# A change to a kernel

A Trainium2 kernel in raw Bass. Each change is traced through the code before it is run; then its result is given, and at the end why.

## The inputs

From the reference program:

~~~python
kernel_name = 'mk_hybrid_d2_jaxref_r8_68a1e7'
~~~

The reference program's inputs, by name, type and shape:

~~~text
L0_attn_a_x: float32 [2, 512, 256]
L0_attn_a_Wq: float32 [256, 2048]
L0_attn_a_Wk: float32 [256, 2048]
L0_attn_a_Wv: float32 [256, 2048]
L0_attn_a_Wo: float32 [2048, 256]
L0_attn_a_betas: float32 [1, 16, 1, 128]
L0_attn_b_Wq: float32 [256, 2048]
L0_attn_b_bq: float32 [2048]
L0_attn_b_Wk: float32 [256, 2048]
L0_attn_b_bk: float32 [2048]
L0_attn_b_Wv: float32 [256, 2048]
L0_attn_b_bv: float32 [2048]
L0_attn_b_Wo: float32 [2048, 256]
L0_attn_b_bo: float32 [256]
L0_ffn_gate_w: float32 [8, 256]
L0_ffn_shared_gate_w: float32 [1, 256]
L0_ffn_shared_gate_up_w: float32 [1408, 256]
L0_ffn_shared_down_w: float32 [256, 704]
L0_ffn_w13: float32 [8, 352, 256]
L0_ffn_w2: float32 [8, 256, 176]
L1_attn_a_Wq: float32 [256, 256]
L1_attn_a_bq: float32 [256]
L1_attn_a_Wk: float32 [64, 256]
L1_attn_a_bk: float32 [64]
L1_attn_a_Wv: float32 [64, 256]
L1_attn_a_bv: float32 [64]
L1_attn_a_Wo: float32 [256, 256]
L1_attn_a_bo: float32 [256]
L1_attn_b_Wq: float32 [256, 256]
L1_attn_b_Wk: float32 [256, 64]
L1_attn_b_Wv: float32 [256, 64]
L1_attn_b_Wout: float32 [256, 256]
L1_ffn_gate_w: float32 [8, 256]
L1_ffn_w1: float32 [8, 256, 352]
L1_ffn_w2: float32 [8, 176, 256]
L1_ffn_sw1: float32 [176, 256]
L1_ffn_sw2: float32 [176, 256]
L1_ffn_sw3: float32 [256, 176]
~~~

## The kernel

This version passes the check below. Parts that the changes do not touch are left out, as marked.

~~~python
from contextlib import ExitStack
import concourse.bass as bass
from concourse import mybir
ALU = mybir.AluOpType
ACT = mybir.ActivationFunctionType
AX = mybir.AxisListType
F32 = mybir.dt.float32
F32R = mybir.dt.float32r
BF16 = mybir.dt.bfloat16
U32 = mybir.dt.uint32
I32 = mybir.dt.int32
P = 128
B, S, D = 2, 512, 256
TOK = B * S
NT = TOK // P
TB = S // P
DC = D // P
HALF = 512
NHALF = TOK // HALF
LN_EPS = 1e-5
NEG = -1e30
N_EXP, TOP_K, INTER = 8, 2, 176
# ... lines 23 to 25 left out
TILES = (TOK * TOP_K + N_EXP * (P - 1)) // P
SH_GATE, SH_UP, SH_DOWN = 0, DC * P, 2 * DC * P
# ... lines 28 to 35 stand in the diff
    return ap.unsqueeze(len(ap.shape)).broadcast_to([*ap.shape, n])
def signals(n):
# ... lines 38 to 40 left out
        self.engine, self.sem, self.n = engine, sem, 0
# ... lines 42 to 61 left out
class Norm:
    def __init__(self, nc, ctx, sem, name, res, banks, xn=None):
        sb = lambda what, shape: ctx.enter_context(nc.sbuf_tensor(f"{name}_{what}", shape, F32))
        self.res, self.banks = res, banks
        self.stats, self.moments = sb("stats", [P, NT, 6]), sb("moments", [P, NT, 2])
        self.var, self.power, self.rstd = sb("var", [P, NT]), sb("power", [P, NT]), sb("rstd", [P, NT])
        self.xn = sb("xn", [P, NT, D]) if xn is None else xn
        self.stats_done, self.moments_done = sem("ln_stats_done"), sem("ln_moments_done")
        self.pool_step, self.rstd_done = sem("ln_pool_step"), sem("ln_rstd_done")
        self.normed, self.turned = sem("ln_normed"), sem("ln_turned")
# ... lines 72 to 110 left out
    def tensor(self, pe):
        for k in range(NHALF * DC):
            h, c = divmod(k, DC)
            pe.wait_ge(self.normed, (h + 1) * TB)
# ... lines 115 to 118 left out
    def scalar(self, act):
        for k in range(NHALF * DC):
            h, c = divmod(k, DC)
            act.wait_ge(self.turned, k + 1)
            act.activation(self.res.xh[:, c, h * HALF:(h + 1) * HALF], self.banks[k],
# ... lines 124 to 144 stand in the diff
        logits_t = sb("logits_t", [P, TOK])
        logits, shifted = sb("logits", [P, NT, GATES]), sb("shifted", [P, NT, N_EXP])
        probs, row_max, row_sum = sb("probs", [P, NT, N_EXP]), sb("row_max", [P, NT]), sb("row_sum", [P, NT])
        gate_exp = sb("gate_exp", [P, NT])
        top8, at8 = sb("top8", [P, NT, 8]), sb("at8", [P, NT, 8], U32)
        at_f = sb("at_f", [P, NT, TOP_K])
        hit = sb("hit", [P, TOP_K, NT, N_EXP])
        hits = sb("hits", [P, NT, N_EXP], BF16)
        token_w = sb("token_w", [P, NT, TOP_K])
        full = sb("full", [P, N_EXP], I32)
        tiles = sb("tiles", [P, N_EXP])
# ... lines 156 to 192 stand in the diff
        block = ctx.enter_context(nc.Block())
# ... lines 194 to 237 stand in the diff
                at = slice(half * HALF, (half + 1) * HALF)
                for c in range(DC):
                    w = slice(column + c * P, column + (c + 1) * P)
# ... lines 241 to 264 stand in the diff
                          start=True, stop=False, skip_group_check=True)
                for t in range(NT):
                    later = NT - t
                    last = pe.matmul(rank_bank[:, (t + 1) * N_EXP:(NT + 1) * N_EXP], ones[:],
# ... lines 269 to 274 stand in the diff
                pe.wait_ge(norm.lo_done, norm.ready(half))
                at = slice(half * HALF, (half + 1) * HALF)
# ... lines 277 to 280 left out
            pe.wait_ge(logits_copied, NHALF)
            for t in range(NT):
# ... lines 283 to 306 stand in the diff
                last.then_inc(xt_ready, 1)
            def expert_up(i):
                pe.wait_ge(xe_done, i + 1)
# ... lines 310 to 316 stand in the diff
                    last = pe.matmul(u_bank[i % 2][:, 0:2 * INTER], xe[:, i % 2, x], expert_of(P, i, w),
                                     start=c == 0, stop=c == DC - 1, skip_group_check=True)
                last.then_inc(u_ready, 1)
            def turn_h(i):
                pe.wait_ge(h_e_done, i + 1)
                if i >= 2:
                    pe.wait_ge(he_done, i - 1)
                else:
                    pe.wait_ge(acc_read, i + 1)
# ... lines 326 to 329 left out
            def expert_down(i):
                pe.wait_ge(he_done, i + 1)
# ... lines 332 to 356 left out
            for i in range(TILES):
# ... lines 358 to 361 left out
                    expert_up(i + 2)
# ... lines 363 to 379 stand in the diff
                               ACT.Copy).then_inc(logits_copied, 1)
            act.wait_ge(shifted_done, 1)
# ... lines 382 to 404 stand in the diff
                act.activation(xe[:, i % 2, :], xt_bank[i % 2][:, 0:D], ACT.Copy).then_inc(xe_done, 1)
            def silu_of(i):
                act.wait_ge(u_ready, i + 1)
# ... lines 408 to 414 stand in the diff
                act.activation(he[0:IHALF, i % 2, :], ht_bank[i % 2][0:IHALF, 0:D], ACT.Copy).then_inc(he_done, 1)
            def y_out(i):
                act.wait_ge(y_ready, i + 1)
# ... lines 418 to 453 stand in the diff
            dve.tensor_tensor(shifted[:], logits[:, :, 0:N_EXP], spread(row_max[:], N_EXP),
                              ALU.subtract).then_inc(shifted_done, 1)
            dve.wait_ge(exp_done, 2 if owner_is_gated else 1)
# ... lines 457 to 465 left out
            then(dve.tensor_copy(at_f[:], at8[:, :, 0:TOP_K]))
            for k in range(TOP_K):
# ... lines 468 to 473 stand in the diff
                then(dve.reciprocal(row_sum[:], row_sum[:]))
                then(dve.tensor_tensor(token_w[:], top8[:, :, 0:TOP_K], spread(row_sum[:], TOP_K), ALU.mult))
            else:
                then(dve.tensor_copy(token_w[:], top8[:, :, 0:TOP_K]))
# ... lines 478 to 544 stand in the diff
GROUPS = HEADS // GROUP
# ... lines 546 to 549 left out
def wide_stage(nc, name, res, t):
    scale = 1.0 / DH ** 0.5
    with ExitStack() as ctx:
        sem = ctx.enter_context(Semaphores(nc, name))
        sb = lambda what, shape, dt=F32: ctx.enter_context(nc.sbuf_tensor(f"{name}_{what}", shape, dt))
        banks = [ctx.enter_context(nc.psum_tensor(f"{name}_bank{i}", [P, HALF], F32)) for i in range(8)]
        acc, s_bank, t_bank, o_bank, fill_bank = banks[:2], banks[2:4], banks[4:6], banks[6], banks[7]
        ring = (*s_bank, *t_bank)
        norm = Norm(nc, ctx, sem, f"{name}_ln", res, [b[:] for b in ring])
        scratch = sb("scratch", [P, 2 * TB, HALF])
# ... lines 560 to 583 left out
        bo_added, acc_read = sem("bo_added"), sem("acc_read")
# ... lines 585 to 600 left out
        def fills_of_step(i, b, h, more):
# ... lines 602 to 605 left out
            mine = [(i + b, 1 - b, kind, f) for kind, f in fills[n * h:n * (h + 1)]]
# ... lines 607 to 660 left out
            def fill(i, b, kind, f, bank):
                both = lambda c, at: (res.xh[:, c, at], res.xl[:, c, at])
                if kind == "k":
                    if f == 0:
                        pe.wait_ge(w_split[0], i + 1)
                    for c in range(DC):
                        last = product(pe, bank[:], weights(0, c, f * DH, DH), both(c, slice(b * S, (b + 1) * S)),
                                       c == 0, c == DC - 1)
                    last.then_inc(k_ready, 1)
                if kind == "q":
                    for j in range(2):
                        sub = slice((2 * f + j) * DH, (2 * f + j + 1) * DH)
                        for c in range(DC):
                            both_batches = tuple(x[:, c, :].rearrange("p (b n) -> p b n", b=B)[:, :, bass.ds(i * P, P)]
                                                 for x in (res.xh, res.xl))
                            last = product(pe, bank[:, j * B * P:(j + 1) * B * P], (wq_hi[:, c, sub], wq_lo[:, c, sub]),
                                           both_batches, j == 0 and c == 0, c == DC - 1)
                    last.then_inc(q_ready, 1)
                if kind == "v":
                    if f == 0:
                        pe.wait_ge(w_split[1], i + 1)
                    for c in range(DC):
                        last = product(pe, bank[:], both(c, slice(b * S + f * P, b * S + (f + 1) * P)),
                                       weights(1, c, 0, WIDE), c == 0, c == DC - 1)
                    last.then_inc(v_ready, 1)
# ... lines 686 to 908 left out
SLOT = P // KV_HEADS
# ... lines 910 to 914 left out
        sem = ctx.enter_context(Semaphores(nc, name))
        sb = lambda what, shape, dt=F32: ctx.enter_context(nc.sbuf_tensor(f"{name}_{what}", shape, dt))
        banks = [ctx.enter_context(nc.psum_tensor(f"{name}_bank{i}", [P, HALF], F32)) for i in range(8)]
        acc, s_bank, t_bank, o_bank = banks[:2], banks[2:5], banks[5:7], banks[7]
        norm = Norm(nc, ctx, sem, f"{name}_ln", res, [b[:] for b in banks[2:6]])
# ... lines 920 to 942 left out
        o_ready, o_hi_done, o_lo_done, out_done, acc_read = (
            sem("o_ready"), sem("o_hi_done"), sem("o_lo_done"), sem("out_done"), sem("acc_read"))
# ... lines 945 to 1210 left out
        sem = ctx.enter_context(Semaphores(nc, name))
        sb = lambda what, shape, dt=F32: ctx.enter_context(nc.sbuf_tensor(f"{name}_{what}", shape, dt))
        banks = [ctx.enter_context(nc.psum_tensor(f"{name}_bank{i}", [P, HALF], F32)) for i in range(8)]
        acc, s_bank, o_bank, sum_bank = banks[:2], banks[2:6], banks[6], banks[7]
        v_bank = (*acc, o_bank, s_bank[2])
        norm = Norm(nc, ctx, sem, f"{name}_ln", res, [b[:] for b in s_bank])
# ... lines 1217 to 1222 left out
        ones = sb("ones", [P, 2])
        raw = sb("raw", [P, 2, S])
# ... lines 1225 to 1250 left out
        o_hi_done, o_lo_done, out_done, acc_read = sem("o_hi_done"), sem("o_lo_done"), sem("out_done"), sem("acc_read")
# ... lines 1252 to 1335 left out
            def spread(b, a, bank):
                if 2 * b + a:
                    pe.wait_ge(rms_applied, 2 * b + a)
                for j in range(TB):
                    last = pe.matmul(bank[:, j * P:(j + 1) * P], rms[:, a, b * TB + j:b * TB + j + 1].broadcast_to([P, P]),
                                     res.ident[:], start=j == 0, stop=True, skip_group_check=True)
                last.then_inc(rms_spread, 1)
# ... lines 1343 to 1537 left out
SEG = 64
# ... lines 1539 to 1544 left out
def recurrent_stage(nc, name, res, t):
    scale = 1.0 / DH ** 0.5
    with ExitStack() as ctx:
        sem = ctx.enter_context(Semaphores(nc, name))
        sb = lambda what, shape, dt=F32: ctx.enter_context(nc.sbuf_tensor(f"{name}_{what}", shape, dt))
        memory_bank = [ctx.enter_context(nc.psum_tensor(f"{name}_memory{b}", [P, 2, HALF], F32)) for b in range(B)]
        work = [ctx.enter_context(nc.psum_tensor(f"{name}_work{i}", [P, HALF], F32)) for i in range(4)]
# ... lines 1552 to 1554 left out
        norm = Norm(nc, ctx, sem, f"{name}_ln", res, [w[:] for w in work],
                    read_nat[:].rearrange("p a b n -> p (a b n)")[:, 0:NT * D].rearrange("p (t d) -> p t d", d=D))
# ... lines 1557 to 1574 left out
        x_reloaded, x_stored, x_back = sem("x_reloaded"), sem("x_stored"), sem("x_back")
# ... lines 1576 to 1590 left out
        O_SLOT = (0, 1, 2, 0)
        o_part = [(t["wa_o"][i:i + 1], O_SLOT[i], 1 + i // 3) for i in range(o_parts)]
        in_slot = (3, 2, 2)
# ... lines 1594 to 1601 left out
        JOBS = [(kind, m) for m in range(CHAINS) for kind in ("v", "q", "turn")]
# ... lines 1603 to 1703 left out
            def fill(G, m, slot, bank, ready):
                b, h = divmod(m, GROUP)
                for c in range(DC):
                    w = slice(c * WIDE + h * DH, c * WIDE + (h + 1) * DH)
                    last = product(pe, bank[:], (w_hi[:, slot, w], w_lo[:, slot, w]),
                                   (res.xh[:, c, batch(b)], res.xl[:, c, batch(b)]), c == 0, c == DC - 1)
                last.then_inc(ready, 1)
# ... lines 1711 to 1909 left out
        def _(dve):
# ... lines 1911 to 1972 left out
            def mix(G, m):
                dve.wait_ge(read_turned, CHAINS * G + m + 1)
                dve.wait_ge(dot_done, signals(CHAINS * G + m + 1))
                halves = lambda ap: ap.rearrange("p (j s n) -> p j s n", s=2, n=SEG)
# ... lines 1977 to 2035 left out
class Residual:
    def __init__(self, nc, ctx):
        sb = lambda what, shape, dt=F32: ctx.enter_context(nc.sbuf_tensor(what, shape, dt))
# ... lines 2039 to 2042 left out
        self.causal = sb("causal", [P, P], BF16)
# ... lines 2044 to 2051 stand in the diff
        block = ctx.enter_context(nc.Block())
        @block.sync
        def _(sp):
# ... lines 2055 to 2063 stand in the diff
            dve.memset(res.zeros[:], 0.0).then_inc(made, 1)
            dve.wait_ge(loaded, 48)
            dve.tensor_copy(res.ident_bf[:], res.ident[:]).then_inc(made, 1)
        @block.gpsimd
        def _(pool):
            pool.wait_ge(made, 1)
            pool.memset(res.causal[:], 0.0).then_inc(made, 1)
            pool.memset(res.zero[:], 0.0).then_inc(made, 1)
            pool.wait_ge(made, 4)
            pool.affine_select(out=res.causal[:], in_=res.causal[:], compare_op=ALU.is_ge, fill=NEG,
                               base=0, pattern=[[-1, P]], channel_multiplier=1).then_inc(made, 1)
            pool.wait_ge(made, 5)
def store_stage(nc, res, out):
    with ExitStack() as ctx:
        stored = ctx.enter_context(nc.semaphore("stored"))
# ... lines 2079 to 2083 left out
STAGES = ['L0_attn_a', 'L0_ffn', 'L0_attn_b', 'L0_ffn', 'L1_attn_a', 'L1_ffn', 'L1_attn_b', 'L1_ffn']
def build_program(nc, t, out, stages=STAGES):
# ... lines 2086 to 2093 stand in the diff
                recurrent_stage(nc, name, res, t)
            if kind == "L0_ffn":
# ... lines 2096 to 2107 left out
    whole = np.zeros((n, P, SH_COLS), np.float32)
    for k in range(n):
        at = slice(k * P, min((k + 1) * P, len(gate)))
# ... lines 2111 to 2117 left out
    whole = np.zeros((N_EXP, P, EXP_COLS), np.float32)
# ... lines 2119 to 2125 left out
    at = 0
# ... lines 2127 to 2130 left out
def routing_layout(np):
    experts, some = np.arange(N_EXP), np.arange(P)
    earlier = (some[:, None] < some[None, :]).astype(np.float32)
# ... lines 2134 to 2141 stand in the diff
    return whole.reshape(*a.shape[:-2], P)
def gqa_layout(np, wq, wk, wv, wo):
# ... lines 2144 to 2193 left out
    half = HD // 2
# ... lines 2195 to 2213 left out
~~~

## The check

Each version is built for the chip and then run in the instruction-level simulator with its race detector on. The run must end, and the outputs must be finite and agree with the reference within bounds. A version can fail by a data race, a semaphore race, a deadlock, NaN or inf, wrong values, a read of memory that it has not written, or a refusal by the build. The simulator fills memory that was never written with NaN and refuses most reads of bytes that still belong to an earlier tile.

## Change 1, to the kernel above

~~~diff
--- before.py
+++ after.py
@@ -28,8 +28,15 @@
 SH_COLS = SH_DOWN + D
 EXP_DOWN = 2 * DC * INTER
 EXP_COLS = EXP_DOWN + 2 * D
-XG_GROUP, XG_RING, Y_RING = 4, 16, 4
-XG_LOADS = -(-TILES // XG_GROUP)
+ROWS = TOP_K * NT
+XG_RING, Y_RING = 8, 4
+AT_ORDER = P
+AT_OWNER = AT_ORDER + 2 * N_EXP * N_EXP
+AT_SLOT = AT_OWNER + TILES * N_EXP
+AT_TILE = AT_SLOT + P
+AT_BLOCK = AT_TILE + TILES
+AT_PART = AT_BLOCK + ROWS
+TABLE_COLS = AT_PART + 2
 def f32(ap):
     return ap.bitcast(F32)
 def spread(ap, n):
@@ -124,21 +131,25 @@
                            ACT.Copy).then_inc(self.hi_done, 1)
 def ffn_stage(nc, name, res, shared, experts, gate_w, routing, scratch, owner_is_gated, renormalise):
     n_shared = shared.shape[0]
-    rows_in, rows_out = scratch
+    n_first = n_shared if n_shared < 4 else n_shared - 2
+    x_rows, y_rows = scratch
     with ExitStack() as ctx:
         sem = ctx.enter_context(Semaphores(nc, name))
         sb = lambda what, shape, dt=F32: ctx.enter_context(nc.sbuf_tensor(f"{name}_{what}", shape, dt))
         banks = [ctx.enter_context(nc.psum_tensor(f"{name}_bank{i}", [P, HALF], F32)) for i in range(8)]
         acc, gate_bank, up_bank = banks[:4], (banks[4], banks[6]), (banks[5], banks[7])
-        logit_bank, token_bank, rank_bank = banks[0:2], banks[2], banks[3]
+        logit_bank, token_bank, rank_bank, list_bank = banks[0:2], banks[2], banks[3], banks[0]
         xt_bank, u_bank, ht_bank, y_bank = (banks[4], banks[7]), banks[5:7], banks[0:2], banks[2:4]
         norm = Norm(nc, ctx, sem, f"{name}_ln", res, [b[:] for b in banks[4:8]])
-        raw = sb("raw", [P, 2, SH_COLS])
+        raw = sb("raw", [P, 3, SH_COLS])
         w_hi, w_lo = sb("w_hi", [P, 3, SH_COLS], F32R), sb("w_lo", [P, 3, SH_COLS], F32R)
         e = sb("expert_w", [P, N_EXP, EXP_COLS])
-        tables = sb("routing", [P, P + 2 * N_EXP * N_EXP + TILES * N_EXP])
-        order = tables[:, P:P + 2 * N_EXP * N_EXP].rearrange("p (a e f) -> p a e f", a=2, e=N_EXP)
-        tile_iota = tables[:, P + 2 * N_EXP * N_EXP:].rearrange("p (i e) -> p i e", e=N_EXP)
+        tables = sb("routing", [P, TABLE_COLS])
+        order = tables[:, AT_ORDER:AT_OWNER].rearrange("p (a e f) -> p a e f", a=2, e=N_EXP)
+        tile_of_expert = tables[:, AT_OWNER:AT_SLOT].rearrange("p (i e) -> p i e", e=N_EXP)
+        slot_iota, tile_iota = tables[:, AT_SLOT:AT_TILE], tables[:, AT_TILE:AT_BLOCK]
+        block_id, partition = tables[:, AT_BLOCK:AT_PART], tables[:, AT_PART:AT_PART + 1]
+        spare_row = tables[:, AT_PART + 1:AT_PART + 2]
         earlier, ones = sb("earlier", [P, P], BF16), sb("ones", [P, P], BF16)
         gate_raw = sb("gate_raw", [P, DC, P])
         gate_hi, gate_lo = sb("gate_hi", [P, DC, P], F32R), sb("gate_lo", [P, DC, P], F32R)
@@ -156,37 +167,42 @@
         before = sb("before", [P, 2, N_EXP, N_EXP])
         base, upto = sb("base", [P, N_EXP]), sb("upto", [P, N_EXP])
         slot, mine = sb("slot", [P, NT, N_EXP]), sb("mine", [P, TOP_K, NT, N_EXP])
-        position_f, position = sb("position_f", [P, TOP_K, NT]), sb("position", [P, TOP_K, NT], U32)
+        position = sb("position", [P, ROWS])
+        in_tile_int, in_tile, in_slot = sb("in_tile_int", [P, ROWS], I32), sb("in_tile", [P, ROWS]), sb("in_slot", [P, ROWS])
+        slot_hit = sb("slot_hit", [P, ROWS, P], BF16)
+        tile_hit = sb("tile_hit", [P, ROWS, 3, TILES], BF16)
+        row, spare = sb("row", [P, TILES]), sb("spare", [P, TILES])
+        to_row, from_row = sb("to_row", [P, TILES], I32), sb("from_row", [P, TILES], I32)
         passed, owner_f = sb("passed", [P, TILES, N_EXP]), sb("owner_f", [P, TILES])
         owner = sb("owner", [P, TILES], I32)
         silu, h_full = sb("silu", [P, NHALF, HALF]), sb("h_full", [P, NHALF, HALF])
         h_hi, h_lo = sb("h_hi", [P, 2, TOK], F32R), sb("h_lo", [P, 2, TOK], F32R)
         xg = sb("xg", [P, XG_RING, D])
-        yg = xg[:].rearrange("p (t k) d -> p t k d", k=TOP_K)
+        yg = sb("yg", [P, TOP_K, NT, D])
         xe = sb("xe", [P, 2, D])
         silu_e, h_e = sb("silu_e", [P, 2, INTER]), sb("h_e", [P, 2, INTER])
         he = sb("he", [P, 2, 2 * P])
         y = sb("y", [P, Y_RING, D])
-        raw_loaded = [sem("raw_loaded0"), sem("raw_loaded1")]
+        raw_loaded = [sem(f"raw_loaded{i}") for i in range(3)]
         raw_hi_done, raw_lo_done = sem("raw_hi_done"), sem("raw_lo_done")
         w_used = sem("w_used")
-        tables_loaded, ones_made = sem("tables_loaded"), sem("ones_made")
+        tables_loaded, earlier_made = sem("tables_loaded"), sem("earlier_made")
         gate_loaded, gate_hi_done, gate_split = sem("gate_loaded"), sem("gate_hi_done"), sem("gate_split")
         logits_ready, logits_copied, logits_back = sem("logits_ready"), sem("logits_copied"), sem("logits_back")
         shifted_done, exp_done, step = sem("shifted_done"), sem("exp_done"), sem("vector_step")
-        hits_done, ranked = sem("hits_done"), sem("ranked")
-        position_done, owner_done = sem("position_done"), sem("owner_done")
-        scattered = sem("scattered")
+        hits_done, ranked, slot_hit_done, listed = sem("hits_done"), sem("ranked"), sem("slot_hit_done"), sem("listed")
+        rows_known, owner_done = sem("rows_known"), sem("owner_done")
+        x_stored = sem("x_stored")
         gate_ready, up_ready = sem("gate_ready"), sem("up_ready")
         silu_done, h_done, h_hi_done, h_lo_done = sem("silu_done"), sem("h_done"), sem("h_hi_done"), sem("h_lo_done")
         acc_read = sem("acc_read")
-        xg_loaded = [sem(f"xg_loaded{g}") for g in range(XG_LOADS)]
+        xg_loaded = [sem(f"xg_loaded{r}") for r in range(XG_RING)]
         xt_ready, xe_done, e_loaded = sem("xt_ready"), sem("xe_done"), sem("expert_w_loaded")
         u_ready, silu_e_done, h_e_done = sem("u_ready"), sem("silu_e_done"), sem("h_e_done")
         ht_ready, he_done = sem("ht_ready"), sem("he_done")
         y_ready, y_done = sem("y_ready"), sem("y_done")
         y_stored = [sem(f"y_stored{r}") for r in range(Y_RING)]
-        y_back = [sem(f"y_back{t}") for t in range(NT)]
+        y_back = [sem(f"y_back{t}") for t in range(NT // 2)]
         at_once = min(3, n_shared)
         def halves(n):
             return w_hi[:, n % 3, :], w_lo[:, n % 3, :]
@@ -194,44 +210,48 @@
         @block.sync
         def _(sp):
             sp.dma_start(gate_raw[:], gate_w).then_inc(gate_loaded, 16)
-            sp.dma_start(tables[:], routing).then_inc(tables_loaded, 16)
             for n in range(n_shared):
-                if n >= 2:
-                    sp.wait_ge(raw_lo_done, n - 1)
-                sp.dma_start(raw[:, n % 2, :], shared[n]).then_inc(raw_loaded[n % 2], 16)
+                if n >= 3:
+                    sp.wait_ge(raw_lo_done, n - 2)
+                sp.dma_start(raw[:, n % 3, :], shared[n]).then_inc(raw_loaded[n % 3], 16)
+                if n == 0:
+                    sp.dma_start(tables[:], routing).then_inc(tables_loaded, 16)
                 if n == at_once - 1:
                     for one in range(N_EXP):
                         sp.dma_start(e[:, one, :], experts[one]).then_inc(e_loaded, 16)
-            for i in range(TILES):
-                sp.wait_ge(y_done, i + 1)
-                sp.dma_start(rows_out[i * P:(i + 1) * P, :], y[:, i % Y_RING, :]).then_inc(y_stored[i % Y_RING], 16)
+            for r in range(Y_RING):
+                sp.wait_ge(y_stored[r], 16 * len(range(r, TILES, Y_RING)))
+            rows = y_rows[0:ROWS * P, :].rearrange("(k t p) d -> p k t d", k=TOP_K, p=P)
+            for n in range(NT // 2):
+                for k in range(TOP_K):
+                    sp.dma_start(yg[:, k, 2 * n:2 * n + 2, :], rows[:, k, 2 * n:2 * n + 2, :]).then_inc(y_back[n], 16)
         @block.gpsimd
         def _(pool):
             norm.gpsimd(pool)
-            pool.wait_ge(res.rows_cleared, 16)
-            pool.wait_ge(norm.normed, NT)
-            pool.wait_ge(position_done, 1)
-            for t in range(NT):
-                for k in range(TOP_K):
-                    pool.indirect_dma_start(
-                        out=rows_in[:, :], out_offset=bass.IndirectOffsetOnAxis(ap=position[:, k, t:t + 1], axis=0),
-                        in_=norm.xn[:, t, :], in_offset=None).then_inc(scattered, 16)
-            pool.wait_ge(scattered, 16 * NT * TOP_K)
-            for g in range(XG_LOADS):
-                first, last = g * XG_GROUP, min((g + 1) * XG_GROUP, TILES)
-                if first >= XG_RING:
-                    pool.wait_ge(xt_ready, last - XG_RING)
-                at = first % XG_RING
-                pool.dma_start(xg[:, at:at + last - first, :],
-                               rows_in[first * P:last * P, :].rearrange("(i p) d -> p i d", p=P)).then_inc(xg_loaded[g], 16)
-            for r in range(Y_RING):
-                pool.wait_ge(y_stored[r], 16 * len(range(r, TILES, Y_RING)))
-            pool.wait_ge(xt_ready, TILES)
-            for t in range(NT):
-                for k in range(TOP_K):
-                    pool.indirect_dma_start(
-                        out=yg[:, t, k, :], out_offset=None, in_=rows_out[:, :],
-                        in_offset=bass.IndirectOffsetOnAxis(ap=position[:, k, t:t + 1], axis=0)).then_inc(y_back[t], 16)
+            for h in range(NHALF):
+                pool.wait_ge(norm.normed, (h + 1) * TB)
+                pool.dma_start(x_rows[h * HALF:(h + 1) * HALF, :].rearrange("(t p) d -> p t d", p=P),
+                               norm.xn[:, h * TB:(h + 1) * TB, :]).then_inc(x_stored, 16)
+            def gather(i):
+                if i >= XG_RING:
+                    pool.wait_ge(xt_ready, i - XG_RING + 1)
+                pool.indirect_dma_start(
+                    out=xg[:, i % XG_RING, :], out_offset=None, in_=x_rows[:, :],
+                    in_offset=bass.IndirectOffsetOnAxis(ap=from_row[:, i:i + 1].bitcast(U32), axis=0)
+                ).then_inc(xg_loaded[i % XG_RING], 16)
+            def scatter(i):
+                pool.wait_ge(y_done, i + 1)
+                pool.indirect_dma_start(
+                    out=y_rows[:, :], out_offset=bass.IndirectOffsetOnAxis(ap=to_row[:, i:i + 1].bitcast(U32), axis=0),
+                    in_=y[:, i % Y_RING, :], in_offset=None).then_inc(y_stored[i % Y_RING], 16)
+            pool.wait_ge(x_stored, 16 * NHALF)
+            pool.wait_ge(rows_known, 1)
+            for i in range(XG_RING):
+                gather(i)
+            for i in range(TILES):
+                scatter(i)
+                if i + XG_RING < TILES:
+                    gather(i + XG_RING)
         @block.tensor
         def _(pe):
             def fill(bank, column, n, half):
@@ -241,24 +261,26 @@
                     last = product(pe, bank[:], (w_hi[:, n % 3, w], w_lo[:, n % 3, w]),
                                    (res.xh[:, c, at], res.xl[:, c, at]), c == 0, c == DC - 1)
                 return last
-            def up(n):
+            def up(n, half):
                 pe.wait_ge(raw_lo_done, n + 1)
-                for half in range(NHALF):
-                    if n:
-                        pe.wait_ge(silu_done, 2 * n + half - 1)
-                    fill(gate_bank[half], SH_GATE, n, half).then_inc(gate_ready, 1)
-                    if n:
-                        pe.wait_ge(h_done, 2 * n + half - 1)
-                    fill(up_bank[half], SH_UP, n, half).then_inc(up_ready, 1)
-            def down(n):
+                if n:
+                    pe.wait_ge(silu_done, 2 * n + half - 1)
+                fill(gate_bank[half], SH_GATE, n, half).then_inc(gate_ready, 1)
+                if n:
+                    pe.wait_ge(h_done, 2 * n + half - 1)
+                fill(up_bank[half], SH_UP, n, half).then_inc(up_ready, 1)
+            def down(n, last_of_run):
                 pe.wait_ge(h_lo_done, 2 * n + 2)
                 for t in range(NT):
                     at = slice(t * P, (t + 1) * P)
                     last = product(pe, acc[t // 2][:, t % 2 * D:(t % 2 + 1) * D],
                                    (h_hi[:, n % 2, at], h_lo[:, n % 2, at]),
                                    (w_hi[:, n % 3, SH_DOWN:SH_DOWN + D], w_lo[:, n % 3, SH_DOWN:SH_DOWN + D]),
-                                   False, n == n_shared - 1)
+                                   False, last_of_run)
                 last.then_inc(w_used, 1)
+            def clear_acc():
+                for bank in acc:
+                    pe.matmul(bank[:], res.zeros[:, 0:P], res.zeros[:], start=True, stop=False, skip_group_check=True)
             def rank():
                 pe.wait_ge(hits_done, 1)
                 pe.matmul(rank_bank[:, 0:NT * N_EXP], earlier[:], hits[:].rearrange("p t e -> p (t e)"),
@@ -269,6 +291,14 @@
                                      hits[:, t:t + 1, :].broadcast_to([P, later, N_EXP]),
                                      start=False, stop=t == NT - 1, skip_group_check=True)
                 last.then_inc(ranked, 1)
+            def list_rows():
+                for h in range(2):
+                    pe.wait_ge(slot_hit_done, h + 1)
+                    for j in range(h * ROWS // 2, (h + 1) * ROWS // 2):
+                        last = pe.matmul(list_bank[:, 0:3 * TILES], slot_hit[:, j, :],
+                                         tile_hit[:, j, :, :].rearrange("p a i -> p (a i)"),
+                                         start=j == 0, stop=j == ROWS - 1, skip_group_check=True)
+                last.then_inc(listed, 1)
             norm.tensor(pe)
             pe.wait_ge(gate_split, 1)
             for half in range(NHALF):
@@ -283,24 +313,27 @@
                 last = pe.matmul(token_bank[:, t * 16:(t + 1) * 16], logits_t[:, t * P:(t + 1) * P], res.ident[:, 0:16],
                                  start=True, stop=True, skip_group_check=True)
             last.then_inc(logits_back, 1)
-            up(0)
+            pe.wait_ge(earlier_made, 2)
+            up(0, 0)
             rank()
-            up(1)
-            pe.wait_ge(position_done, 1)
-            for bank in acc:
-                pe.matmul(bank[:], res.zeros[:, 0:P], res.zeros[:], start=True, stop=False, skip_group_check=True)
-            down(0)
-            for n in range(2, n_shared):
-                up(n)
-                down(n - 1)
-            down(n_shared - 1)
+            up(0, 1)
+            up(1, 0)
+            up(1, 1)
+            list_rows()
+            pe.wait_ge(rows_known, 1)
+            clear_acc()
+            down(0, False)
+            for n in range(2, n_first):
+                up(n, 0)
+                up(n, 1)
+                down(n - 1, False)
+            down(n_first - 1, True)
             def turn_x(i):
-                if i % XG_GROUP == 0:
-                    pe.wait_ge(xg_loaded[i // XG_GROUP], 16)
+                pe.wait_ge(xg_loaded[i % XG_RING], 16 * (i // XG_RING) + 16)
                 if i >= 2:
                     pe.wait_ge(xe_done, i - 1)
                 else:
-                    pe.wait_ge(h_done, 2 * n_shared)
+                    pe.wait_ge(h_done, 2 * n_first)
                 for c in range(DC):
                     last = pe.transpose(xt_bank[i % 2][:, c * P:(c + 1) * P],
                                         xg[:, i % XG_RING, c * P:(c + 1) * P], res.ident[:])
@@ -310,7 +343,7 @@
                 if i >= 2:
                     pe.wait_ge(h_e_done, i - 1)
                 else:
-                    pe.wait_ge(h_done, 2 * n_shared)
+                    pe.wait_ge(h_done, 2 * n_first)
                 for c in range(DC):
                     x = slice(c * P, (c + 1) * P)
                     w = slice(c * 2 * INTER, (c + 1) * 2 * INTER)
@@ -363,17 +396,32 @@
                 expert_down(i)
                 if i + 1 < TILES:
                     turn_h(i + 1)
+            if n_first < n_shared:
+                pe.wait_ge(xe_done, TILES)
+                pe.wait_ge(h_e_done, TILES)
+                up(n_first, 0)
+                up(n_first, 1)
+                pe.wait_ge(he_done, TILES)
+                pe.wait_ge(y_done, TILES)
+                clear_acc()
+                for n in range(n_first + 1, n_shared):
+                    up(n, 0)
+                    up(n, 1)
+                    down(n - 1, False)
+                down(n_shared - 1, True)
         @block.scalar
         def _(act):
             def high(n):
                 if n >= 3:
                     act.wait_ge(w_used, n - 2)
-                act.wait_ge(raw_loaded[n % 2], 16 * (n // 2) + 16)
-                act.activation(halves(n)[0], raw[:, n % 2, :], ACT.Copy).then_inc(raw_hi_done, 1)
+                act.wait_ge(raw_loaded[n % 3], 16 * (n // 3) + 16)
+                act.activation(halves(n)[0], raw[:, n % 3, :], ACT.Copy).then_inc(raw_hi_done, 1)
             act.wait_ge(gate_loaded, 16)
             act.activation(gate_hi[:], gate_raw[:], ACT.Copy).then_inc(gate_hi_done, 1)
             high(0)
             norm.scalar(act)
+            for n in range(1, at_once):
+                high(n)
             for half in range(NHALF):
                 act.wait_ge(logits_ready, half + 1)
                 act.activation(logits_t[:, half * HALF:(half + 1) * HALF], logit_bank[half][:],
@@ -382,23 +430,23 @@
             act.activation(probs[:], shifted[:], ACT.Exp).then_inc(exp_done, 1)
             if owner_is_gated:
                 act.activation(gate_exp[:], logits[:, :, N_EXP], ACT.Exp, scale=-1.0).then_inc(exp_done, 1)
-            for n in range(1, at_once):
-                high(n)
-            for n in range(n_shared):
-                for half in range(NHALF):
-                    act.wait_ge(gate_ready, 2 * n + half + 1)
-                    if n:
-                        act.wait_ge(h_done, 2 * n + half - 1)
-                    act.activation(silu[:, half, :], gate_bank[half][:], ACT.Silu).then_inc(silu_done, 1)
-                if n >= 2:
-                    act.wait_ge(w_used, n - 1)
-                for half in range(NHALF):
-                    act.wait_ge(h_done, 2 * n + half + 1)
-                    act.activation(h_hi[:, n % 2, half * HALF:(half + 1) * HALF], h_full[:, half, :],
-                                   ACT.Copy).then_inc(h_hi_done, 1)
-                if 1 <= n and n + 2 < n_shared:
-                    high(n + 2)
-            def x_high(i):
+            def shared_run(some):
+                for n in some:
+                    for half in range(NHALF):
+                        act.wait_ge(gate_ready, 2 * n + half + 1)
+                        if n:
+                            act.wait_ge(h_done, 2 * n + half - 1)
+                        act.activation(silu[:, half, :], gate_bank[half][:], ACT.Silu).then_inc(silu_done, 1)
+                    if n >= 2:
+                        act.wait_ge(w_used, n - 1)
+                    for half in range(NHALF):
+                        act.wait_ge(h_done, 2 * n + half + 1)
+                        act.activation(h_hi[:, n % 2, half * HALF:(half + 1) * HALF], h_full[:, half, :],
+                                       ACT.Copy).then_inc(h_hi_done, 1)
+                    if 1 <= n and n + 2 < n_shared:
+                        high(n + 2)
+            shared_run(range(n_first))
+            def x_out(i):
                 act.wait_ge(xt_ready, i + 1)
                 if i >= 2:
                     act.wait_ge(u_ready, i - 1)
@@ -408,7 +456,7 @@
                 if i >= 2:
                     act.wait_ge(h_e_done, i - 1)
                 act.activation(silu_e[:, i % 2, :], u_bank[i % 2][:, 0:INTER], ACT.Silu).then_inc(silu_e_done, 1)
-            def h_high(i):
+            def h_out(i):
                 act.wait_ge(ht_ready, i + 1)
                 if i >= 2:
                     act.wait_ge(y_ready, i - 1)
@@ -418,36 +466,52 @@
                 if i >= Y_RING:
                     act.wait_ge(y_stored[i % Y_RING], 16 * (i // Y_RING))
                 act.activation(y[:, i % Y_RING, :], y_bank[i % 2][:, 0:D], ACT.Copy).then_inc(y_done, 1)
-            x_high(0)
-            x_high(1)
+            x_out(0)
+            x_out(1)
             silu_of(0)
-            x_high(2)
+            x_out(2)
             silu_of(1)
-            h_high(0)
+            h_out(0)
             for i in range(TILES):
                 if i + 3 < TILES:
-                    x_high(i + 3)
+                    x_out(i + 3)
                 if i + 2 < TILES:
                     silu_of(i + 2)
                 y_out(i)
                 if i + 1 < TILES:
-                    h_high(i + 1)
+                    h_out(i + 1)
+            shared_run(range(n_first, n_shared))
         @block.vector
         def _(dve):
             then = Chain(dve, step)
             def low(n):
                 hi, lo = halves(n)
                 dve.wait_ge(raw_hi_done, n + 1)
-                dve.tensor_tensor(lo, raw[:, n % 2, :], f32(hi), ALU.subtract).then_inc(raw_lo_done, 1)
-            dve.memset(ones[:], 1.0)
+                dve.tensor_tensor(lo, raw[:, n % 3, :], f32(hi), ALU.subtract).then_inc(raw_lo_done, 1)
+            def h_of(n, half):
+                dve.wait_ge(silu_done, 2 * n + half + 1)
+                dve.wait_ge(up_ready, 2 * n + half + 1)
+                if n:
+                    dve.wait_ge(h_hi_done, 2 * n + half - 1)
+                    dve.wait_ge(h_lo_done, 2 * n + half - 1)
+                dve.tensor_tensor(h_full[:, half, :], up_bank[half][:], silu[:, half, :], ALU.mult).then_inc(h_done, 1)
+            def h_low(n, half):
+                at = slice(half * HALF, (half + 1) * HALF)
+                dve.wait_ge(h_hi_done, 2 * n + half + 1)
+                dve.wait_ge(h_done, 2 * n + half + 1)
+                dve.tensor_tensor(h_lo[:, n % 2, at], h_full[:, half, :], f32(h_hi[:, n % 2, at]),
+                                  ALU.subtract).then_inc(h_lo_done, 1)
+            dve.memset(ones[:], 1.0).then_inc(earlier_made, 1)
             norm.statistics(dve)
-            dve.wait_ge(tables_loaded, 16)
-            dve.tensor_copy(earlier[:], tables[:, 0:P])
             dve.wait_ge(gate_hi_done, 1)
             dve.tensor_tensor(gate_lo[:], gate_raw[:], f32(gate_hi[:]), ALU.subtract).then_inc(gate_split, 1)
             norm.normalise(dve)
             low(0)
             norm.low_parts(dve)
+            for n in range(1, at_once):
+                low(n)
+            dve.wait_ge(tables_loaded, 16)
+            dve.tensor_copy(earlier[:], tables[:, 0:P]).then_inc(earlier_made, 1)
             dve.wait_ge(logits_back, 1)
             then(dve.tensor_copy(logits[:], token_bank[:, 0:NT * 16].rearrange("p (t g) -> p t g", g=16)[:, :, 0:GATES]))
             then(dve.tensor_reduce(row_max[:], logits[:, :, 0:N_EXP], AX.X, ALU.max))
@@ -468,6 +532,66 @@
                 last = dve.tensor_tensor(hit[:, k, :, :], res.iota[:], spread(at_f[:, :, k], N_EXP), ALU.is_equal)
             then(last)
             dve.tensor_tensor(hits[:], hit[:, 0, :, :], hit[:, 1, :, :], ALU.add).then_inc(hits_done, 1)
+            h_of(0, 0)
+            dve.wait_ge(ranked, 1)
+            then(dve.tensor_scalar(full[:], rank_bank[:, NT * N_EXP:(NT + 1) * N_EXP], float(P - 1), None,
+                                   ALU.add))
+            then(dve.tensor_scalar(full[:], full[:], 7, None, ALU.logical_shift_right))
+            then(dve.tensor_copy(tiles[:], full[:]))
+            then(dve.tensor_tensor(before[:], order, tiles[:].unsqueeze(1).unsqueeze(1).broadcast_to([P, 2, N_EXP, N_EXP]),
+                                   ALU.mult))
+            then(dve.tensor_reduce(base[:], before[:, 0, :, :], AX.X, ALU.add))
+            then(dve.tensor_tensor(slot[:], rank_bank[:, 0:NT * N_EXP].rearrange("p (t e) -> p t e", e=N_EXP),
+                                   base[:].unsqueeze(1).broadcast_to([P, NT, N_EXP]), ALU.add))
+            then(dve.tensor_tensor(mine[:], hit[:], slot[:].unsqueeze(1).broadcast_to([P, TOP_K, NT, N_EXP]), ALU.mult))
+            then(dve.tensor_reduce(position[:].rearrange("p (k t) -> p k t", k=TOP_K), mine[:], AX.X, ALU.add))
+            then(dve.tensor_copy(in_tile_int[:], position[:]))
+            then(dve.tensor_scalar(in_tile_int[:], in_tile_int[:], 7, None, ALU.logical_shift_right))
+            then(dve.tensor_copy(in_tile[:], in_tile_int[:]))
+            dve.scalar_tensor_tensor(in_slot[:], in_tile[:], -float(P), position[:], ALU.mult, ALU.add)
+            then(dve.tensor_tensor(tile_hit[:, :, 2, :], tile_iota.unsqueeze(1).broadcast_to([P, ROWS, TILES]),
+                                   spread(in_tile[:], TILES), ALU.is_equal))
+            dve.tensor_tensor(tile_hit[:, :, 0, :], tile_hit[:, :, 2, :], spread(block_id, TILES), ALU.mult)
+            then(dve.tensor_scalar(tile_hit[:, :, 1, :], tile_hit[:, :, 2, :], partition, None, ALU.mult))
+            for h in range(2):
+                some = slice(h * ROWS // 2, (h + 1) * ROWS // 2)
+                dve.tensor_tensor(slot_hit[:, some, :], slot_iota.unsqueeze(1).broadcast_to([P, ROWS // 2, P]),
+                                  spread(in_slot[:, some], P), ALU.is_equal).then_inc(slot_hit_done, 1)
+            h_of(0, 1)
+            h_low(0, 0)
+            dve.wait_ge(listed, 1)
+            found = list_bank[:, 0:3 * TILES].rearrange("p (a i) -> p a i", a=3)
+            then(dve.tensor_scalar(row[:], found[:, 0, :], float(P), None, ALU.mult))
+            then(dve.tensor_tensor(row[:], row[:], found[:, 1, :], ALU.add))
+            then(dve.tensor_scalar(spare[:], found[:, 2, :], partition, None, ALU.mult))
+            then(dve.tensor_tensor(row[:], row[:], spare[:], ALU.subtract))
+            then(dve.tensor_scalar(to_row[:], row[:], spare_row, None, ALU.add))
+            dve.tensor_scalar(from_row[:], to_row[:], TOK - 1, None, ALU.bitwise_and).then_inc(rows_known, 1)
+            h_low(0, 1)
+            then(dve.tensor_reduce(upto[:], before[:, 1, :, :], AX.X, ALU.add))
+            then(dve.tensor_tensor(passed[:], tile_of_expert, upto[:].unsqueeze(1).broadcast_to([P, TILES, N_EXP]),
+                                   ALU.is_ge))
+            then(dve.tensor_reduce(owner_f[:], passed[:], AX.X, ALU.add))
+            dve.tensor_scalar(owner[:], owner_f[:], float(N_EXP - 1), None, ALU.min).then_inc(owner_done, 1)
+            def shared_run(some):
+                for n in some:
+                    for half in range(NHALF):
+                        h_of(n, half)
+                    for half in range(NHALF):
+                        h_low(n, half)
+                    if 1 <= n and n + 2 < n_shared:
+                        low(n + 2)
+            def add_shared(b, run):
+                dve.wait_ge(w_used, run)
+                if owner_is_gated:
+                    for t in (2 * b, 2 * b + 1):
+                        last = dve.scalar_tensor_tensor(res.x[:, t, :], acc[b][:, t % 2 * D:(t % 2 + 1) * D], gate_exp[:, t:t + 1],
+                                                        res.x[:, t, :], ALU.mult, ALU.add)
+                else:
+                    two = res.x[:, 2 * b:2 * b + 2, :]
+                    last = dve.tensor_tensor(two, acc[b][:].rearrange("p (t d) -> p t d", d=D), two, ALU.add)
+                last.then_inc(acc_read, 1)
+            shared_run(range(1, n_first))
             if renormalise:
                 then(dve.tensor_tensor(row_sum[:], top8[:, :, 0], top8[:, :, 1], ALU.add))
                 then(dve.tensor_scalar(row_sum[:], row_sum[:], 1e-20, None, ALU.add))
@@ -478,67 +602,26 @@
             if owner_is_gated:
                 then(dve.tensor_scalar(gate_exp[:], gate_exp[:], 1.0, None, ALU.add))
                 then(dve.reciprocal(gate_exp[:], gate_exp[:]))
-            dve.wait_ge(ranked, 1)
-            then(dve.tensor_scalar(full[:], rank_bank[:, NT * N_EXP:(NT + 1) * N_EXP], float(P - 1), None,
-                                   ALU.add))
-            then(dve.tensor_scalar(full[:], full[:], 7, None, ALU.logical_shift_right))
-            then(dve.tensor_copy(tiles[:], full[:]))
-            then(dve.tensor_tensor(before[:], order[:], tiles[:].unsqueeze(1).unsqueeze(1).broadcast_to([P, 2, N_EXP, N_EXP]),
-                                   ALU.mult))
-            dve.tensor_reduce(upto[:], before[:, 1, :, :], AX.X, ALU.add)
-            then(dve.tensor_reduce(base[:], before[:, 0, :, :], AX.X, ALU.add))
-            then(dve.tensor_tensor(slot[:], rank_bank[:, 0:NT * N_EXP].rearrange("p (t e) -> p t e", e=N_EXP),
-                                   base[:].unsqueeze(1).broadcast_to([P, NT, N_EXP]), ALU.add))
-            then(dve.tensor_tensor(mine[:], hit[:], slot[:].unsqueeze(1).broadcast_to([P, TOP_K, NT, N_EXP]), ALU.mult))
-            then(dve.tensor_reduce(position_f[:], mine[:], AX.X, ALU.add))
-            dve.tensor_copy(position[:], position_f[:]).then_inc(position_done, 1)
-            then(dve.tensor_tensor(passed[:], tile_iota[:], upto[:].unsqueeze(1).broadcast_to([P, TILES, N_EXP]),
-                                   ALU.is_ge))
-            then(dve.tensor_reduce(owner_f[:], passed[:], AX.X, ALU.add))
-            dve.tensor_scalar(owner[:], owner_f[:], float(N_EXP - 1), None, ALU.min).then_inc(owner_done, 1)
-            for n in range(1, at_once):
-                low(n)
-            for n in range(n_shared):
-                for half in range(NHALF):
-                    dve.wait_ge(silu_done, 2 * n + half + 1)
-                    dve.wait_ge(up_ready, 2 * n + half + 1)
-                    if n:
-                        dve.wait_ge(h_hi_done, 2 * n + half - 1)
-                        dve.wait_ge(h_lo_done, 2 * n + half - 1)
-                    dve.tensor_tensor(h_full[:, half, :], up_bank[half][:], silu[:, half, :], ALU.mult).then_inc(h_done, 1)
-                for half in range(NHALF):
-                    at = slice(half * HALF, (half + 1) * HALF)
-                    dve.wait_ge(h_hi_done, 2 * n + half + 1)
-                    dve.wait_ge(h_done, 2 * n + half + 1)
-                    dve.tensor_tensor(h_lo[:, n % 2, at], h_full[:, half, :], f32(h_hi[:, n % 2, at]),
-                                      ALU.subtract).then_inc(h_lo_done, 1)
-                if 1 <= n and n + 2 < n_shared:
-                    low(n + 2)
-            def add_shared(b):
-                dve.wait_ge(w_used, n_shared)
-                if owner_is_gated:
-                    for t in (2 * b, 2 * b + 1):
-                        last = dve.scalar_tensor_tensor(res.x[:, t, :], acc[b][:, t % 2 * D:(t % 2 + 1) * D], gate_exp[:, t:t + 1],
-                                                        res.x[:, t, :], ALU.mult, ALU.add)
-                else:
-                    two = res.x[:, 2 * b:2 * b + 2, :]
-                    last = dve.tensor_tensor(two, acc[b][:].rearrange("p (t d) -> p t d", d=D), two, ALU.add)
-                last.then_inc(acc_read, 1)
-            def h_of(i):
+            def h_of_tile(i):
                 dve.wait_ge(silu_e_done, i + 1)
                 if i >= 2:
                     dve.wait_ge(ht_ready, i - 1)
                 dve.tensor_tensor(h_e[:, i % 2, :], u_bank[i % 2][:, INTER:2 * INTER], silu_e[:, i % 2, :],
                                   ALU.mult).then_inc(h_e_done, 1)
             for b in range(4):
-                add_shared(b)
+                add_shared(b, n_first)
             for i in range(TILES):
-                h_of(i)
+                h_of_tile(i)
             dve.wait_ge(acc_read, 4)
+            if n_first < n_shared:
+                shared_run(range(n_first, n_shared))
+                for b in range(4):
+                    add_shared(b, n_shared)
+                dve.wait_ge(acc_read, 8)
             for t in range(NT):
-                dve.wait_ge(y_back[t], 16 * TOP_K)
+                dve.wait_ge(y_back[t // 2], 16 * TOP_K)
                 for k in range(TOP_K):
-                    then(dve.scalar_tensor_tensor(res.x[:, t, :], yg[:, t, k, :], token_w[:, t, k:k + 1], res.x[:, t, :],
+                    then(dve.scalar_tensor_tensor(res.x[:, t, :], yg[:, k, t, :], token_w[:, t, k:k + 1], res.x[:, t, :],
                                                   ALU.mult, ALU.add))
 HEADS, DH = 16, 128
 GROUP = 4
@@ -2044,8 +2127,7 @@
         self.zeros = sb("zeros", [P, HALF], BF16)
         self.zero = sb("zero", [P, 1])
         self.iota = sb("iota", [P, NT, N_EXP])
-        self.rows_cleared = ctx.enter_context(nc.semaphore("rows_cleared"))
-def load_stage(nc, res, x, consts, rows_in):
+def load_stage(nc, res, x, consts):
     with ExitStack() as ctx:
         loaded = ctx.enter_context(nc.semaphore("start_loaded"))
         made = ctx.enter_context(nc.semaphore("constants_made"))
@@ -2055,9 +2137,6 @@
             sp.dma_start(res.ident[:], consts["ident"]).then_inc(loaded, 16)
             sp.dma_start(res.x[:], x.rearrange("b (t p) d -> p (b t) d", p=P)).then_inc(loaded, 16)
             sp.dma_start(res.iota[:], consts["iota"]).then_inc(loaded, 16)
-            sp.wait_ge(made, 1)
-            sp.dma_start(rows_in.rearrange("(i p) d -> p i d", p=P),
-                         res.zeros[:].bitcast(F32).unsqueeze(1).broadcast_to([P, TILES, D])).then_inc(res.rows_cleared, 16)
             sp.wait_ge(loaded, 48)
         @block.vector
         def _(dve):
@@ -2086,8 +2165,9 @@
     with ExitStack() as ctx:
         res = Residual(nc, ctx)
         t = {**t, "x_mid": nc.dram_tensor("x_mid", (B, S, D), F32, kind="Internal").ap()}
-        rows = [nc.dram_tensor(f"expert_rows_{way}", (TILES * P, D), F32, kind="Internal").ap() for way in ("in", "out")]
-        load_stage(nc, res, t["x"], t, rows[0])
+        rows = [nc.dram_tensor("normed_rows", (TOK, D), F32, kind="Internal").ap(),
+                nc.dram_tensor("expert_rows", (ROWS * P + P, D), F32, kind="Internal").ap()]
+        load_stage(nc, res, t["x"], t)
         for n, kind in enumerate(stages):
             name = f"s{n}"
             if kind == "L0_attn_a":
@@ -2134,8 +2214,10 @@
     base = P * (experts[None, :] < experts[:, None])
     upto = experts[None, :] <= experts[:, None]
     tiles = np.repeat(np.arange(TILES), N_EXP)
-    row = np.concatenate([base.ravel(), upto.ravel(), tiles]).astype(np.float32)
-    return np.concatenate([earlier, np.broadcast_to(row, (P, len(row)))], 1)
+    row = np.concatenate([base.ravel(), upto.ravel(), tiles, some, np.arange(TILES),
+                          np.arange(ROWS) - ROWS]).astype(np.float32)
+    partition = some[:, None].astype(np.float32)
+    return np.concatenate([earlier, np.broadcast_to(row, (P, len(row))), partition, ROWS * P + partition], 1)
 def slots(np, a):
     whole = np.zeros((*a.shape[:-2], KV_HEADS, SLOT), a.dtype)
     whole[..., :HD] = a
~~~

### Trace

1. Hunks in order.
 - Constants: ROWS = 16, XG_RING 16→8, table offsets.
 - ffn_stage buffers: `raw` has 3 slots, `yg` is separate, `list_bank` = bank 0; new `slot_hit`, `tile_hit`, `to_row`, `from_row`; semaphores `earlier_made`, `slot_hit_done`, `listed`, `rows_known`, `x_stored`.
 - sync: three-slot weight loads, plain loads of `yg`.
 - gpsimd: stores normed rows, then gathers and scatters per tile.
 - tensor: `up` per half, `list_rows`, `clear_acc`, a second shared run.
 - scalar and vector: reordered, with `shared_run` split at `n_first`.
 - load_stage: clearing of rows removed. build_program: `normed_rows` [1024, 256], `expert_rows` [2176, 256]. routing_layout: extra columns.

2. Do the table offsets agree with the layout? TILES = (2048 + 1016)//128 = 23. Columns: 128 order start, 256 owner, 440 slot, 568 tile, 591 block, 607 partition, 609 total. The numpy side concatenates 128 + (64+64+184+128+23+16) + 1 + 1 = 609. They match.

3. Is the inverted list arithmetically right? For assignment j = 8k+t of partition p, `tile_hit` plane 2 is a one-hot of position>>7, plane 0 holds j−16, plane 1 holds p. `slot_hit` is the one-hot of the position within its tile. The matmuls over j = 0..15 leave, at slot s and tile i, j−16, p and 1. Then `row` = 128(j−16)+p−s, and adding `spare_row` = 2048+s gives 128j+p. For j=0, p=5 that is 5; for j=15, p=127 it is 2047. An unoccupied slot has zeros, so `to_row` = 2048+s. All bf16 values are integers of magnitude at most 127, hence exact.

4. Is `from_row` in range? `TOK - 1` = 1023, and 128(8k+t)+p masked gives 128t+p, the row where `x_rows` holds that token. A spare entry becomes s, a written finite row. So padding brings no NaN even though clearing is gone. The mask is a raw-bit operation on int32 with an integer immediate, as the existing shift by 7 is.

5. Are DVE producers visible? `to_row` goes through `then` before `from_row`, whose increment is `rows_known`. `in_slot` and `tile_hit` plane 0 are not chained themselves, but a later chained instruction stands between each and its reader or signal. Chain's body is left out; the name and earlier use indicate wait-after-increment. PE reads both after `slot_hit_done`.

6. Can the new order deadlock at the start? DVE does low(0), low(1), low(2), needing `raw_hi_done` 1..3; ACT now does high(1), high(2) before the logits copies, needing only loads. PE waits `earlier_made` 2: one from `ones`, one from `earlier`. up(0,0) allows silu and h_of(0,0), h_done = 1. rank() then gives `ranked`. up(0,1) has no h wait beyond n=0; up(1,0) needs silu_done 1 and h_done 1; up(1,1) needs 2 and 2. DVE reaches h_of(0,1) after issuing both `slot_hit` halves, needing up_ready 2, already supplied. `h_low(0,0)` needs ACT's h_hi, which needs h_done 2, supplied just above. list_rows follows and DVE proceeds. No cycle.

7. PSUM reuse of bank 0: ACT's logit copy ends before PE's `logits_copied` wait; list matmuls follow. `clear_acc` follows `rows_known`, after all reads of `found`, `rank_bank` and `token_bank`. Closed by `pe.wait_ge(rows_known, 1)`.

8. Second shared run. With n_shared = 6, say, n_first = 4. `high(n + 2)` at n=3 prepares weight 5 before the experts, so SP finishes its weight loads early. PE then waits xe_done 23 and h_e_done 23 (banks 4..7 free), does up(4), waits he_done and y_done 23 (banks 0..3 free), clears, does up(5), down(4), down(5). DVE enters its run after all 23 h_of_tile and acc_read 4, and add_shared waits w_used 6. ACT enters after the last y_out. The ring h_hi[n%2] is guarded by w_used n−1. This holds.

9. Gather ring: gather(i) for i≥8 waits xt_ready i−7, meaning tile i−8 was transposed. turn_x waits 16*(i//8)+16 on its own slot's semaphore, so one DMA is in flight per semaphore. gather(22) comes after scatter(14). No stall: PE's lookahead is about three tiles.

10. Scatter: `pool.wait_ge(y_done, i + 1)` then an indirect write to `y_rows` at `to_row[:, i]`. Which writes can overlap? ACT's y_out(i) waits y_stored of tile i−4, so scatter(i) is ordered after scatter(i−4). Nothing orders scatter(i) after i−1, i−2 or i−3: y_done comes from ACT's copy, not from an earlier DMA. Are destinations disjoint? Occupied slots yes. Spare slots no: slot s of every partly filled tile goes to the same row 2048+s.

11. Does the overlap happen? 2048 assignments over 8 experts need at most 23 tiles and commonly fewer; each unowned trailing tile has all 128 slots spare. Two such neighbours, such as 21 and 22, both write rows 2048..2175. Partial last tiles of neighbouring experts, about two or three tiles apart, also share high slots. The Trainium skill's DMA page states that two DMAs through the same engine or queue are not ordered, and only the completion semaphore orders them. So these are unordered writes to the same DRAM bytes.

12. Do they change values? Rows 2048 and up are never read: SP loads `y_rows[0:ROWS * P, :]`. So the result stays right; only the race detector can object. The old kernel also left sixteen scatters in flight, but with unique rows, so its passing does not show that overlapping rows are tolerated. How finely the detector resolves indirect destinations is unseen.

13. Return loads: SP waits 16·6 on y_stored 0..2 and 16·5 on y_stored 3, covering 23 tiles. Every row below 2048 was written. Each `y_back[n]` collects two DMAs and DVE waits 32. Closed.

14. Space: growth is about 18 KiB (yg +16, xg −8, hits about 6, raw 3, tables under 1). The printed FFN buffers and residual come to about 180 KB, below roughly 208 KiB.

15. Weighing: lists, banks, waits and space close. The one open fault is step 10, unordered scatters into shared spare rows, harmless to values but a DRAM write-write race by the code. The forecast is a data race, with real doubt because the detector may not resolve indirect rows or may accept same-queue writes.

Verdict before the run: it fails with a data race (chance of passing: 50 in 100).

### Result

The version failed with a data race.

~~~text
RaceCondition: Single-core race (core 0)
WRITE(expert_rows) without proper synchronization with prior op WRITE(expert_rows) that updates s1_y_stored2 to 16, but this WRITE only waited on s1_y_stored2 >= 0. Both are SDMA packets (numbered per (queue, engine) ring, over the whole run, in the order their producers registered them): prior is packet #14 on SWDGE queue 0 (qPoolDynamic) engine 0; current is packet #20 on SWDGE queue 0 (qPoolDynamic) engine 0: same ring (engine 0), but no packet from #14 up to (not including) #20 carries DMB or WB, and a bit on the later packet itself orders nothing before it. Remedy: DMB or WB on the earlie [cut]
Prior Instruction I-3693 :  PL DMACopy out=[dt.float32@expert_rows_set:[[256, 2176], [1, 256]]] in=[dt.float32@s1_y_set+512:[[1024, 128], [1, 256]], dt.uint32@s1_to_row_set+2:[[23, 128], [1, 1]], R[Pool_last_index_3691]] queue=qPoolDynamic mode=Copy oob_is_err=True cce_op=AluOpType.bypass single_packet=False ant_dge_precooked=False  update:S[s1_y_stored2]+=16
Current Instruction I-3717 :  PL DMACopy out=[dt.float32@expert_rows_set:[[256, 2176], [1, 256]]] in=[dt.float32@s1_y_set+256:[[1024, 128], [1, 256]], dt.uint32@s1_to_row_set+5:[[23, 128], [1, 1]], R[Pool_last_index_3715]] queue=qPoolDynamic mode=Copy oob_is_err=True cce_op=AluOpType.bypass single_packet=False ant_dge_precooked=False  update:S[s1_y_stored1]+=16
~~~

## Trying a fix

Steps 10 and 11 found it: scatter(2) (`to_row`+2, packet #14) and scatter(5) (`to_row`+5, packet #20) share spare rows of `expert_rows`, with `s1_y_stored2` unawaited. The message's remedy is cut. Spare rows private to each tile remove the overlap and leave the scatters in flight.

~~~diff
--- before.py
+++ after.py
@@ -37,5 +37,5 @@
 AT_BLOCK = AT_TILE + TILES
 AT_PART = AT_BLOCK + ROWS
-TABLE_COLS = AT_PART + 2
+TABLE_COLS = AT_PART + 1 + TILES
 def f32(ap):
     return ap.bitcast(F32)
@@ -150,5 +150,5 @@
         slot_iota, tile_iota = tables[:, AT_SLOT:AT_TILE], tables[:, AT_TILE:AT_BLOCK]
         block_id, partition = tables[:, AT_BLOCK:AT_PART], tables[:, AT_PART:AT_PART + 1]
-        spare_row = tables[:, AT_PART + 1:AT_PART + 2]
+        spare_row = tables[:, AT_PART + 1:TABLE_COLS]
         earlier, ones = sb("earlier", [P, P], BF16), sb("ones", [P, P], BF16)
         gate_raw = sb("gate_raw", [P, DC, P])
@@ -564,7 +564,7 @@
             then(dve.tensor_scalar(row[:], found[:, 0, :], float(P), None, ALU.mult))
             then(dve.tensor_tensor(row[:], row[:], found[:, 1, :], ALU.add))
-            then(dve.tensor_scalar(spare[:], found[:, 2, :], partition, None, ALU.mult))
+            then(dve.tensor_tensor(spare[:], found[:, 2, :], spare_row, ALU.mult))
             then(dve.tensor_tensor(row[:], row[:], spare[:], ALU.subtract))
-            then(dve.tensor_scalar(to_row[:], row[:], spare_row, None, ALU.add))
+            then(dve.tensor_tensor(to_row[:], row[:], spare_row, ALU.add))
             dve.tensor_scalar(from_row[:], to_row[:], TOK - 1, None, ALU.bitwise_and).then_inc(rows_known, 1)
             h_low(0, 1)
@@ -2167,5 +2167,5 @@
         t = {**t, "x_mid": nc.dram_tensor("x_mid", (B, S, D), F32, kind="Internal").ap()}
         rows = [nc.dram_tensor("normed_rows", (TOK, D), F32, kind="Internal").ap(),
-                nc.dram_tensor("expert_rows", (ROWS * P + P, D), F32, kind="Internal").ap()]
+                nc.dram_tensor("expert_rows", ((ROWS + TILES) * P, D), F32, kind="Internal").ap()]
         load_stage(nc, res, t["x"], t)
         for n, kind in enumerate(stages):
@@ -2216,7 +2216,8 @@
     tiles = np.repeat(np.arange(TILES), N_EXP)
     row = np.concatenate([base.ravel(), upto.ravel(), tiles, some, np.arange(TILES),
-                          np.arange(ROWS) - ROWS]).astype(np.float32)
+                          np.arange(ROWS)]).astype(np.float32)
     partition = some[:, None].astype(np.float32)
-    return np.concatenate([earlier, np.broadcast_to(row, (P, len(row))), partition, ROWS * P + partition], 1)
+    spare = ROWS * P + P * np.arange(TILES, dtype=np.float32) + partition
+    return np.concatenate([earlier, np.broadcast_to(row, (P, len(row))), partition, spare], 1)
 def slots(np, a):
     whole = np.zeros((*a.shape[:-2], KV_HEADS, SLOT), a.dtype)
~~~

Occupied slots still give 128j+p; a spare slot gives 2048+128i+s, at most 4991 of 4992 rows, so no two scatters meet. All values are exact in fp32, and `from_row` stays within 1023. The table grows to 631 columns, 88 bytes per partition. The risks are an unseen fixed width of the routing input, or a detector that does not resolve rows; the pair 2 and 5, rather than 0 and 1, suggests that it does. Chance of passing: 80 in 100.

The patched version passed the check.

The pass confirms that spare rows private to each tile end the overlap, with the scatters still in flight; the patched version was not run on a chip. It cures the fault by removing the shared bytes and adds no wait. It gives up only space: 22 more table columns and 22 more blocks of 128 rows in `expert_rows`. The printed code shows no other place with shared spare rows.

## Why change 1 failed

The rule is in the Trainium skill's DMA page: being on one queue does not order two DMAs' writes, and the ordering that a kernel author has is a wait on the earlier DMA's completion semaphore. Before the change every assignment's `position` was its own row, and each tile's result went to its own block of `rows_out`, so unordered writes never met. Only the checker objects: `y_rows[0:ROWS * P, :]` never reads rows from 2048 up, so a chip's values would be unharmed (not run).

The trace in hindsight. Steps 10 and 11 decided it: the reported pair is the i−3 case.

Step 6 is false in one number: `h_low(0,0)` needs ACT's h_hi, "which needs h_done 2". With n=0 and half=0, `act.wait_ge(h_done, 2 * n + half + 1)` waits for 1; no cycle still follows.

Step 5 says that "PE reads both", but PE never reads `in_slot`; DVE reads it to make `slot_hit`, and PE reads `slot_hit` and `tile_hit`. Step 5 also rests on Chain's left-out body, step 9 on the left-out lookahead, and step 14 on an estimate.

The failure and the patched version's pass together settle the doubt of steps 12 and 15: indirect rows are resolved, and same-queue writes are not accepted as ordered.

To carry over. When padding entries of an indirect scatter are sent to dump rows, check that scatters in flight together have distinct dump rows, even if nobody reads them; being on the same queue does not order their writes.
